# Scan and mixture-of-experts layer: batch 0's attention projections run in the free slots of the last scan step, with the q/k bias tile in the weight pool

A Trainium2 kernel in Tile, reviewed for correctness before it was run.

## The reference

~~~python
import numpy as np
import jax
import jax.numpy as jnp
def _softmax(x, axis=-1):
    return jax.nn.softmax(x, axis=axis)
def _gelu(x):
    return jax.nn.gelu(x, approximate=True)
def _silu(x):
    return jax.nn.silu(x)
def _sigmoid(x):
    return jax.nn.sigmoid(x)
def _layernorm(x, axis=-1, eps=1e-05):
    m = jnp.mean(x, axis=axis, keepdims=True)
    v = jnp.var(x, axis=axis, keepdims=True)
    return (x - m) / jnp.sqrt(v + eps)
def _scatter_add(tgt, idx, src, axis=0):
    return tgt.at[idx].add(src)
def _segment_sum(src, seg, n):
    return jax.ops.segment_sum(src, seg, n)
kernel_name = 'mk_seq_postln_d1_jaxref_r4_8a79c0'
def setup_inputs(seed: int=0):
    np.random.seed(seed)
    _w = jnp.asarray
    def _L0_attn_setup():
        import jax, jax.numpy as jnp
        import numpy as np
        from functools import partial
        B_, L_, H_, DIN_, K_, N_, R_ = (2, 512, 256, 512, 4, 16, 64)
        def _selective_scan(x, delta, A, Bm, Cm, D):
            dA = jnp.exp(jnp.einsum('bld,dn->bldn', delta, A))
            dBx = jnp.einsum('bld,bln->bldn', delta * x, Bm)
            b, l, d, n = dA.shape
            def step(z, inp):
                dA_t, dBx_t, c_t = inp
                z = dA_t * z + dBx_t
                y = jnp.einsum('bdn,bn->bd', z, c_t)
                return (z, y)
            z0 = jnp.zeros((b, d, n), x.dtype)
            _, ys = jax.lax.scan(step, z0, (jnp.moveaxis(dA, 1, 0), jnp.moveaxis(dBx, 1, 0), jnp.moveaxis(Cm, 1, 0)))
            y = jnp.moveaxis(ys, 0, 1)
            return y + x * D
        key = jax.random.key(seed)
        ks = jax.random.split(key, 9)
        s = lambda f: 1.0 / f ** 0.5
        A = jnp.tile(jnp.arange(1, N_ + 1, dtype=jnp.float32)[None, :], (DIN_, 1))
        return {'hidden_states': jax.random.normal(ks[0], (B_, L_, H_), jnp.float32), 'w_in': jax.random.normal(ks[1], (2 * DIN_, H_), jnp.float32) * s(H_), 'w_conv': jax.random.normal(ks[2], (DIN_, 1, K_), jnp.float32) * s(DIN_), 'w_xproj': jax.random.normal(ks[3], (R_ + 2 * N_, DIN_), jnp.float32) * s(DIN_), 'w_dt': jax.random.normal(ks[4], (DIN_, R_), jnp.float32) * s(R_), 'b_dt': jnp.zeros((DIN_,), jnp.float32), 'A_log': jnp.log(A), 'D': jnp.ones((DIN_,), jnp.float32), 'w_out': jax.random.normal(ks[5], (H_, DIN_), jnp.float32) * s(DIN_)}
    _L0_attn_in = _L0_attn_setup()
    def _L0_ffn_setup():
        import jax, jax.numpy as jnp
        import numpy as np
        NUM_HEADS = 16
        TOP_K = 2
        key = jax.random.key(seed)
        ks = jax.random.split(key, 5)
        B, S, D, E = (4, 512, 256, 8)
        scale = 0.02
        return {'x': jax.random.normal(ks[0], (B, S, D), dtype=jnp.float32), 'W_qkv': jax.random.normal(ks[1], (D, 3 * D), dtype=jnp.float32) * scale, 'b_qkv': jnp.zeros((3 * D,), dtype=jnp.float32), 'W_gate': jax.random.normal(ks[2], (D, E), dtype=jnp.float32) * scale, 'b_gate': jnp.zeros((E,), dtype=jnp.float32), 'W_experts': jax.random.normal(ks[3], (E, D, D), dtype=jnp.float32) * scale, 'b_experts': jnp.zeros((E, D), dtype=jnp.float32)}
    _L0_ffn_in = _L0_ffn_setup()
    _d = {'L0_attn_hidden_states': _L0_attn_in['hidden_states'], 'L0_attn_w_in': _L0_attn_in['w_in'], 'L0_attn_w_conv': _L0_attn_in['w_conv'], 'L0_attn_w_xproj': _L0_attn_in['w_xproj'], 'L0_attn_w_dt': _L0_attn_in['w_dt'], 'L0_attn_b_dt': _L0_attn_in['b_dt'], 'L0_attn_A_log': _L0_attn_in['A_log'], 'L0_attn_D': _L0_attn_in['D'], 'L0_attn_w_out': _L0_attn_in['w_out'], 'L0_ffn_W_qkv': _L0_ffn_in['W_qkv'], 'L0_ffn_b_qkv': _L0_ffn_in['b_qkv'], 'L0_ffn_W_gate': _L0_ffn_in['W_gate'], 'L0_ffn_b_gate': _L0_ffn_in['b_gate'], 'L0_ffn_W_experts': _L0_ffn_in['W_experts'], 'L0_ffn_b_experts': _L0_ffn_in['b_experts']}
    _x0 = _d['L0_attn_hidden_states']
    _d['L0_attn_hidden_states'] = jax.random.normal(jax.random.fold_in(jax.random.key(seed), 1), (8, 1024, 256), dtype=_x0.dtype)
    del _x0
    return _d
def reference(L0_attn_hidden_states, L0_attn_w_in, L0_attn_w_conv, L0_attn_w_xproj, L0_attn_w_dt, L0_attn_b_dt, L0_attn_A_log, L0_attn_D, L0_attn_w_out, L0_ffn_W_qkv, L0_ffn_b_qkv, L0_ffn_W_gate, L0_ffn_b_gate, L0_ffn_W_experts, L0_ffn_b_experts):
    def _L0_attn_ref(hidden_states, w_in, w_conv, w_xproj, w_dt, b_dt, A_log, D, w_out):
        import jax, jax.numpy as jnp
        import numpy as np
        from functools import partial
        B_, L_, H_, DIN_, K_, N_, R_ = (2, 512, 256, 512, 4, 16, 64)
        def _selective_scan(x, delta, A, Bm, Cm, D):
            dA = jnp.exp(jnp.einsum('bld,dn->bldn', delta, A))
            dBx = jnp.einsum('bld,bln->bldn', delta * x, Bm)
            b, l, d, n = dA.shape
            def step(z, inp):
                dA_t, dBx_t, c_t = inp
                z = dA_t * z + dBx_t
                y = jnp.einsum('bdn,bn->bd', z, c_t)
                return (z, y)
            z0 = jnp.zeros((b, d, n), x.dtype)
            _, ys = jax.lax.scan(step, z0, (jnp.moveaxis(dA, 1, 0), jnp.moveaxis(dBx, 1, 0), jnp.moveaxis(Cm, 1, 0)))
            y = jnp.moveaxis(ys, 0, 1)
            return y + x * D
        b, l, h = hidden_states.shape
        d_in, n = A_log.shape
        hs_res = hidden_states @ w_in.T
        hs, res = (hs_res[..., :d_in], hs_res[..., d_in:])
        xc = jnp.moveaxis(hs, 1, 2)
        xc = jax.lax.conv_general_dilated(xc, w_conv, window_strides=(1,), padding=[(K_ - 1, 0)], dimension_numbers=('NCH', 'OIH', 'NCH'), feature_group_count=d_in)
        hs = jax.nn.silu(jnp.moveaxis(xc, 1, 2))
        A = -jnp.exp(A_log)
        x_dbl = hs @ w_xproj.T
        dt, Bm, Cm = (x_dbl[..., :R_], x_dbl[..., R_:R_ + n], x_dbl[..., R_ + n:])
        delta = jax.nn.softplus(dt @ w_dt.T + b_dt)
        y = _selective_scan(hs, delta, A, Bm, Cm, D)
        y = y * jax.nn.silu(res)
        return y @ w_out.T
    def _L0_ffn_ref(x, W_qkv, b_qkv, W_gate, b_gate, W_experts, b_experts):
        import jax, jax.numpy as jnp
        import numpy as np
        NUM_HEADS = 16
        TOP_K = 2
        B, S, D = x.shape
        H = NUM_HEADS
        hd = D // H
        E = W_gate.shape[-1]
        qkv = (x @ W_qkv + b_qkv).reshape(B, S, 3, H, hd)
        q, k, v = (qkv[:, :, 0], qkv[:, :, 1], qkv[:, :, 2])
        attn = jnp.einsum('bqhd,bkhd->bhqk', q, k) / jnp.sqrt(jnp.asarray(hd, x.dtype))
        attn = jax.nn.softmax(attn, axis=-1)
        attn_out = jnp.einsum('bhqk,bkhd->bqhd', attn, v).reshape(B, S, D)
        gate = jax.nn.softmax(x @ W_gate + b_gate, axis=-1)
        top_g, top_i = jax.lax.top_k(gate, TOP_K)
        combine = jnp.sum(jax.nn.one_hot(top_i, E, dtype=x.dtype) * top_g[..., None], axis=2)
        expert_out = jnp.einsum('bsd,edf->bsef', x, W_experts) + b_experts
        moe_out = jnp.einsum('bsef,bse->bsf', expert_out, combine)
        return attn_out + moe_out
    x = L0_attn_hidden_states
    x = _layernorm(x + _L0_attn_ref(x, L0_attn_w_in, L0_attn_w_conv, L0_attn_w_xproj, L0_attn_w_dt, L0_attn_b_dt, L0_attn_A_log, L0_attn_D, L0_attn_w_out), axis=-1)
    x = _layernorm(x + _L0_ffn_ref(x, L0_ffn_W_qkv, L0_ffn_b_qkv, L0_ffn_W_gate, L0_ffn_b_gate, L0_ffn_W_experts, L0_ffn_b_experts), axis=-1)
    return x
_drawn_inputs = setup_inputs
def setup_inputs(seed=0):
    import zlib
    import numpy as np
    out = dict(_drawn_inputs(seed))
    spreads = {'L0_attn_b_dt': (0.0, 2.0),
     'L0_attn_D': (1.0, 0.6),
     'L0_ffn_b_qkv': (0.0, 0.1),
     'L0_ffn_b_gate': (0.0, 0.1),
     'L0_ffn_b_experts': (0.0, 0.329)}
    factors = {'L0_attn_w_xproj': 8.0,
     'L0_attn_w_dt': 8.0,
     'L0_attn_A_log': 28.819,
     'L0_ffn_W_qkv': 5.679}
    for name, (base, spread) in spreads.items():
        noise = np.random.default_rng([zlib.crc32(name.encode()), seed]).standard_normal(out[name].shape)
        drawn = base * np.exp(spread * noise) if base else spread * noise
        out[name] = jnp.asarray(drawn.astype(out[name].dtype))
    for name, factor in factors.items():
        out[name] = (out[name] * factor).astype(out[name].dtype)
    return out
~~~

## The kernel before

This version deadlocked:

~~~text
DeadlockException: Deadlock detected!
Tile lg_14_11374 (needed by I-11403, InstTensorCopy from kernel.py::281) is waiting for a slot of tag 'lg' of pool 's_1' (bufs=1); all of that tag's slots are held by bqk0_11134.
Tile ex_15_3_11440 (needed by I-11441, InstDMACopy from kernel.py::446) is waiting for a slot of tag 'ex' of pool 's_2' (bufs=2); all of that tag's slots are held by ex_15_1_11079, ex_15_2_11264.
Tile pv0_3_11460 (needed by I-11461, InstMatmult from kernel.py::380) is waiting for a slot of tag 'mm' of pool 's_psm' (bufs=3); all of that tag's slots are held by pg_14_11361, pq0_3_11395, pv0_2_11445.
If the tiles on a line above must be live at the same time, raise bufs= for their tag or give some of them another tag.
  line 842, in kernel: with tile.TileContext(nc) as tc:
~~~

~~~python
from contextlib import ExitStack
import concourse.bass as bass
import concourse.tile as tile
from concourse import mybir
from concourse._compat import with_exitstack
from concourse.masks import make_identity
F32 = mybir.dt.float32
F32R = mybir.dt.float32r
AF = mybir.ActivationFunctionType
ALU = mybir.AluOpType
AX = mybir.AxisListType
PSUM = bass.MemoryType.PSUM
DRAM = bass.MemoryType.DRAM
P = 128
H = 256
DIN = 512
NS = 16
R = 64
KC = 4
CH = DIN // P
HK = H // P
LT = 512
NH = 16
HD = 16
VW = HD + 1
NE = 8
EPS = 1e-5
def step(gen):
    if gen is not None:
        next(gen, None)
def drain(gen):
    if gen is not None:
        for _ in gen:
            pass
SLOTS = """
ph1 e12 ph2 e13 ph3 e14 e15 po0
po1 po2 po3 - - pc0 pc1 -
- - - yt0 yt1 pr0 pr1 pg
- - - - - pc2 pc3 -
- px0 px1 - e0 pd0 pd1 gt
- e1 bi0 e2 bi1 pd2 pd3 e3
- e4 e5 e6 - pr2 pr3 e7
- e8 e9 pt0 pt1 e10 e11 ph0
""".split()
@with_exitstack
def scan_moe_layer(
    ctx, tc, ident, x, w_in, w_conv, w_x, w_dt, b_dt, a_log, d_skip, w_out, sel, rep,
    w_gate, b_gate, w_exp, b_exp, acc, x2T, w_qkv, b_qk, qk0, v0,
):
    nc = tc.nc
    NB, L, _ = x.shape
    NSTEP = L // LT
    TT = LT // P
    NM, NR, ND = 4, 4, 32
    ORDER = (0, 2, 1, 3)
    wp = ctx.enter_context(tc.tile_pool(name="s_w", bufs=1))
    p1 = ctx.enter_context(tc.tile_pool(name="s_1", bufs=1))
    p2 = ctx.enter_context(tc.tile_pool(name="s_2", bufs=2))
    p5 = ctx.enter_context(tc.tile_pool(name="s_5", bufs=5))
    p6 = ctx.enter_context(tc.tile_pool(name="s_6", bufs=6))
    ps_y = ctx.enter_context(tc.tile_pool(name="s_psy", bufs=1, space=PSUM))
    ps_a = ctx.enter_context(tc.tile_pool(name="s_psa", bufs=3, space=PSUM))
    ps_b = ctx.enter_context(tc.tile_pool(name="s_psb", bufs=1, space=PSUM))
    ps_m = ctx.enter_context(tc.tile_pool(name="s_psm", bufs=3, space=PSUM))
    dp = ctx.enter_context(tc.tile_pool(name="s_dram", bufs=2, space=DRAM))
    steps = [(b, s) for b in range(NB) for s in range(NSTEP)]
    NSTEPS, QUADS = len(steps), CH * 4
    K = NSTEPS * QUADS
    work = [{} for _ in steps]
    quads = {}
    def load_x(i, tag):
        b, s = steps[i]
        pool = p1 if tag == "xp" else p2
        t = work[i][tag] = pool.tile([P, TT, H], F32, tag=tag, name=f"{tag}_{b}_{s}")
        nc.sync.dma_start(t, x[b, s * LT : (s + 1) * LT, :].rearrange("(t p) h -> p t h", p=P))
    load_x(0, "xp")
    wi = wp.tile([P, HK, 2 * DIN], F32, name="wi")
    nc.sync.dma_start(wi, w_in.rearrange("(k p) d -> p k d", p=P))
    wc = wp.tile([P, CH, NR], F32, name="wc")
    nc.sync.dma_start(wc, w_conv)
    sl = wp.tile([P, ND], F32, name="sl")
    nc.sync.dma_start(sl, sel)
    wx = wp.tile([P, CH, R + 48], F32, name="wx")
    nc.vector.memset(wx, 0.0)
    wxr = w_x.rearrange("(c p) r -> p c r", p=P)
    nc.sync.dma_start(wx[:, :, 0 : R + NS], wxr[:, :, 0 : R + NS])
    nc.sync.dma_start(wx[:, :, R + 32 : R + 48], wxr[:, :, R + NS : R + 2 * NS])
    wd = wp.tile([R, DIN], F32, name="wd")
    nc.sync.dma_start(wd, w_dt)
    bd = wp.tile([P, CH], F32, name="bd")
    nc.sync.dma_start(bd, b_dt)
    dd = wp.tile([P, CH], F32, name="dd")
    nc.sync.dma_start(dd, d_skip)
    am = wp.tile([P, CH, 4, NR], F32, name="am")
    nc.sync.dma_start(am.rearrange("p c g r -> p (c g r)"), a_log)
    wo = wp.tile([P, CH, H], F32, name="wo")
    nc.sync.dma_start(wo, w_out.rearrange("(c p) h -> p c h", p=P))
    rp = wp.tile([R + NS, 2, P], F32, name="rp")
    nc.sync.dma_start(rp[R : R + NS].rearrange("n g p -> n (g p)"), rep)
    cw = wp.tile([P, CH, NR, ND], F32, name="cw")
    for c in range(CH):
        for r in range(NR):
            nc.vector.tensor_scalar_mul(cw[:, c, r, :], sl, wc[:, c, r : r + 1])
    amf = am.rearrange("p c g r -> p (c g r)")
    nc.scalar.activation(amf, amf, AF.Exp)
    nc.vector.tensor_scalar_mul(amf, amf, -1.0)
    dg = wp.tile([P, CH, P], F32, name="dg")
    for c in range(CH):
        nc.vector.tensor_scalar_mul(dg[:, c, :], ident, dd[:, c : c + 1])
    half = wp.tile([P, TT], F32, name="half")
    nc.gpsimd.memset(half, -0.5)
    zero = wp.tile([P, KC - 1], F32, name="zero")
    nc.gpsimd.memset(zero, 0.0)
    wg = wp.tile([P, HK, NE], F32, name="wg")
    nc.sync.dma_start(wg, w_gate.rearrange("(k p) e -> p k e", p=P))
    bg = wp.tile([1, NE], F32, name="bg")
    nc.sync.dma_start(bg, b_gate.unsqueeze(0))
    one = wp.tile([1, P], F32, name="one")
    nc.gpsimd.memset(one, 1.0)
    be = wp.tile([NE, H], F32, name="be")
    nc.sync.dma_start(be, b_exp)
    we = wp.tile([P, HK, NE, H], F32, name="we")
    lower = wp.tile([P, NE, NE], F32, name="lower")
    nc.gpsimd.memset(lower, 1.0)
    nc.gpsimd.affine_select(
        out=lower, in_=lower, compare_op=ALU.is_gt, fill=0.0, base=0,
        pattern=[[1, NE], [-1, NE]], channel_multiplier=0,
    )
    state = wp.tile([P, CH, 4, NR], F32, name="state")
    def bank(name):
        return ps_m.tile([P, LT], F32, tag="mm", name=name)
    def transposed(name, xt, k):
        pt = bank(name)
        for t in range(TT):
            nc.tensor.transpose(pt[:, t * P : (t + 1) * P], xt[:, t, k * P : (k + 1) * P], ident)
        return pt
    def unit_pt(i, k):
        o = work[i]
        pt = transposed(f"pt_{i}_{k}", o["xp"], k)
        if k == 0:
            o["xT"] = p1.tile([P, HK, LT], F32, tag="xT", name=f"xT_{i}")
        yield 2, lambda: nc.scalar.copy(o["xT"][:, k, :], pt)
    def project(name, i, col):
        pr = bank(name)
        for k in range(HK):
            nc.tensor.matmul(pr, wi[:, k, col : col + P], work[i]["xT"][:, k, :], start=(k == 0), stop=(k == HK - 1))
        return pr
    def load_taps(i, c):
        b, s = steps[i]
        t = work[i]["hx", c] = p2.tile([P, NR, LT], F32, tag="hx", name=f"hx_{i}_{c}")
        src = work[i]["hd", c].rearrange("(r d) t -> d r t", d=ND)
        for k in range(KC):
            nc.sync.dma_start(t[ND * k : ND * k + ND], src[:, :, s * LT + k : s * LT + k + LT])
    def unit_ph(i, c):
        b, s = steps[i]
        o = work[i]
        ph = project(f"ph_{i}_{c}", i, c * P)
        hd = work[i - 1]["hd", c] if s else dp.tile([P, KC - 1 + L], F32, tag=f"hd{c}", name=f"hd_{b}_{c}")
        o["hd", c] = hd
        def read():
            hs = p2.tile([P, LT], F32, tag="hs", name=f"hs_{i}_{c}")
            nc.scalar.copy(hs, ph)
            if s == 0:
                nc.sync.dma_start(hd[:, 0 : KC - 1], zero)
            nc.sync.dma_start(hd[:, KC - 1 + s * LT : KC - 1 + (s + 1) * LT], hs)
            if c < 2:
                load_taps(i, c)
        yield 2, read
    def unit_pc(i, c):
        o = work[i]
        pc = o["pc", c] = bank(f"pc_{i}_{c}")
        hx = o.pop(("hx", c))
        for r in range(NR):
            nc.tensor.matmul(pc[ND * r : ND * r + ND, :], cw[:, c, r, :], hx[:, r, :], start=True, stop=True)
        if c < 2:
            load_taps(i, c + 2)
        def read():
            for d in (c - 1, c):
                o["u", d] = p6.tile([P, LT], F32, tag="u", name=f"u_{i}_{d}")
                nc.scalar.activation(o["u", d], o.pop(("pc", d)), AF.Silu)
        if c % 2:
            yield 2, read
    def unit_px(i, j):
        o = work[i]
        if j == 0:
            o["px"] = bank(f"px_{i}")
        px = o["px"]
        for c in (2 * j, 2 * j + 1):
            nc.tensor.matmul(px[: R + 48, :], wx[:, c, :], o["u", c], start=(c == 0), stop=(c == CH - 1))
        def read():
            xd = o["xd"] = p2.tile([R + 48, LT], F32, tag="xd", name=f"xd_{i}")
            nc.scalar.copy(xd, px[: R + 48, :])
            bc = o["bc"] = dp.tile([2, NS, LT], F32, tag="bc", name=f"bc_{i}")
            for a in range(2):
                nc.sync.dma_start(bc[a], xd[R + 32 * a : R + 32 * a + NS, :])
        if j:
            yield 2, read
    def unit_pd(i, c):
        o = work[i]
        pd = o["pd", c] = bank(f"pd_{i}_{c}")
        nc.tensor.matmul(pd, wd[:, c * P : (c + 1) * P], o["xd"][0:R, :], start=True, stop=True)
        def read():
            for d in (c - 1, c):
                du = p2.tile([P, 2, LT], F32, tag="du", name=f"du_{i}_{d}")
                nc.scalar.activation(du[:, 0, :], o.pop(("pd", d)), AF.Softplus, bias=bd[:, d : d + 1])
                nc.gpsimd.tensor_mul(du[:, 1, :], du[:, 0, :], o["u", d])
                dl = o["dl", d] = dp.tile([P, 2, LT], F32, tag=f"dl{d}", name=f"dl_{i}_{d}")
                nc.sync.dma_start(dl, du)
        if c % 2:
            yield 2, read
    def unit_pr(i, c):
        o = work[i]
        o["pr", c] = project(f"pr_{i}_{c}", i, DIN + c * P)
        if c == 0:
            o["g"] = p2.tile([P, CH, LT], F32, tag="g", name=f"g_{i}")
        def read():
            for d in (c - 1, c):
                nc.scalar.activation(o["g"][:, d, :], o.pop(("pr", d)), AF.Silu)
        if c % 2:
            yield 2, read
    def unit_po(i, t):
        o = work[i]
        xt = o["xf"]
        if t == 0:
            for key, shape in (("mv", [P, TT, 2]), ("rs", [P, TT]), ("nm", [P, TT])):
                o[key] = p1.tile(shape, F32, tag=f"ln_{key}", name=f"{key}_s{i}")
        mv, rs, nm = o["mv"], o["rs"], o["nm"]
        po = bank(f"po_{i}_{t}")
        for c in range(CH):
            nc.tensor.matmul(
                po[:, 0:H], o["g"][:, c, t * P : (t + 1) * P], wo[:, c, :], start=(c == 0), stop=(c == CH - 1)
            )
        def read():
            nc.vector.tensor_add(xt[:, t, :], po[:, 0:H], xt[:, t, :])
            st = p2.tile([P, 6], F32, tag="ln_st", name=f"st_s{i}_{t}")
            nc.vector.bn_stats(st, xt[:, t, :])
            nc.vector.bn_aggr(mv[:, t, :], st)
        def scale():
            nc.gpsimd.tensor_scalar_add(rs, mv[:, :, 1], EPS)
            nc.gpsimd.tensor_tensor(rs, rs, half, ALU.pow)
            nc.gpsimd.tensor_mul(nm, mv[:, :, 0], rs)
            nc.gpsimd.tensor_scalar_mul(nm, nm, -1.0)
        def apply():
            for j in (t - 1, t):
                nc.scalar.activation(xt[:, j, :], xt[:, j, :], AF.Identity, bias=nm[:, j : j + 1], scale=rs[:, j : j + 1])
        yield 2, read
        if t == TT - 1:
            yield 2, scale
        if t % 2:
            yield 9 - t // 2, apply
    def unit_yt(i, k):
        b, s = steps[i]
        o = work[i]
        pt = transposed(f"yt_{i}_{k}", o["xf"], k)
        if k == 0:
            o["yT"] = p1.tile([P, HK, LT], F32, tag="yT", name=f"yT_{i}")
        def read():
            nc.scalar.copy(o["yT"][:, k, :], pt)
            if k == HK - 1:
                nc.sync.dma_start(x2T[b][:, :, s * LT : (s + 1) * LT], o["yT"])
        yield 2, read
    def unit_pg(i, _):
        o = work[i]
        pg = bank(f"pg_{i}")[:, 0 : TT * NE].rearrange("p (t e) -> p t e", e=NE)
        for t in range(TT):
            for k in range(HK):
                nc.tensor.matmul(
                    pg[:, t, :], o["yT"][:, k, t * P : (t + 1) * P], wg[:, k, :], start=(k == 0), stop=False
                )
            nc.tensor.matmul(pg[:, t, :], one, bg, start=False, stop=True)
        full = [P, TT, NE, NE]
        lg = p1.tile([P, TT, NE], F32, tag="lg", name=f"lg_{i}")
        mx = p1.tile([P, TT], F32, tag="gmx", name=f"gmx_{i}")
        ex = p1.tile([P, TT, NE], F32, tag="gex", name=f"gex_{i}")
        sm = p1.tile([P, TT, 1], F32, tag="gsm", name=f"gsm_{i}")
        pairs = p1.tile([P, 2] + full[1:], F32, tag="gp", name=f"gp_{i}")
        gt, eq = pairs[:, 0], pairs[:, 1]
        rk = p1.tile([P, TT, NE], F32, tag="grk", name=f"grk_{i}")
        cb = o["cb"] = p1.tile([P, TT, NE], F32, tag="gcb", name=f"gcb_{i}")
        def logits():
            nc.scalar.copy(lg, pg)
            nc.vector.tensor_reduce(mx, pg, AX.X, ALU.max, negate=True)
        def compare():
            for t in range(TT):
                nc.scalar.activation(ex[:, t, :], pg[:, t, :], AF.Exp, bias=mx[:, t : t + 1], accum_out=sm[:, t, :])
            other = lg.unsqueeze(2).to_broadcast(full)
            own = pg.unsqueeze(3).to_broadcast(full)
            nc.vector.tensor_tensor(gt, other, own, ALU.is_gt)
            nc.vector.tensor_tensor(eq, other, own, ALU.is_equal)
        def ties():
            nc.vector.reciprocal(sm, sm)
            nc.gpsimd.tensor_mul(eq, eq, lower.unsqueeze(1).to_broadcast(full))
            nc.gpsimd.tensor_add(gt, gt, eq)
        def rank():
            nc.vector.tensor_reduce(rk, gt, AX.X, ALU.add)
        def chosen():
            nc.gpsimd.tensor_scalar(rk, rk, 1.5, None, ALU.is_lt)
            nc.gpsimd.tensor_mul(ex, ex, sm.to_broadcast([P, TT, NE]))
            nc.gpsimd.tensor_mul(cb, rk, ex)
        yield 2, logits
        yield 3, compare
        yield 4, ties
        yield 8, rank
        yield 9, chosen
    def unit_gt(i, _):
        o = work[i]
        pc = bank(f"pgt_{i}")
        for t in range(TT):
            nc.tensor.matmul(pc[:NE, t * P : (t + 1) * P], o["cb"][:, t, :], ident, start=True, stop=True)
        def read():
            o["cT"] = p1.tile([NE, LT], F32, tag="gp", name=f"gcT_{i}")
            nc.scalar.copy(o["cT"], pc[:NE, :])
        yield 2, read
    def unit_bi(i, t2):
        o = work[i]
        pe = bank(f"pbi_{i}_{t2}").rearrange("p (e f) -> p e f", e=2)
        for j in range(2):
            t = 2 * t2 + j
            nc.tensor.matmul(pe[:, j, :], o["cT"][:, t * P : (t + 1) * P], be, start=True, stop=True)
        xt = o["xf"][:, 2 * t2 : 2 * t2 + 2, :]
        yield 2, lambda: nc.vector.tensor_add(xt, pe, xt)
    def unit_e(i, n):
        b, s = steps[i]
        o = work[i]
        t, e2 = divmod(n, NE // 2)
        xt = o["xf"]
        pe = bank(f"pe_{i}_{n}")
        for k in range(HK):
            nc.tensor.matmul(
                pe, o["yT"][:, k, t * P : (t + 1) * P],
                we[:, k, 2 * e2 : 2 * e2 + 2, :].rearrange("p e f -> p (e f)"),
                start=(k == 0), stop=(k == HK - 1),
            )
        def read():
            for j in range(2):
                e = 2 * e2 + j
                nc.vector.scalar_tensor_tensor(
                    xt[:, t, :], pe[:, j * H : (j + 1) * H], o["cb"][:, t, e : e + 1], xt[:, t, :], ALU.mult, ALU.add
                )
            if n == 2 * NE - 1:
                nc.sync.dma_start(acc[b][s * LT : (s + 1) * LT, :].rearrange("(t p) h -> p t h", p=P), xt)
        yield 2, read
    last = {}
    def load_last(h):
        if h == 0:
            last["wr"] = p2.tile([P, HK, 3 * H], F32, tag="hx", name="wr0")
            nc.sync.dma_start(last["wr"], w_qkv.rearrange("(k p) f -> p k f", p=P))
            last["bqk"] = p1.tile([P, 2, HK], F32, tag="lg", name="bqk0")
            nc.sync.dma_start(last["bqk"], b_qk)
            last["va"] = p2.tile([P, TT, VW * NH], F32, tag="hx", name="va0")
            nc.gpsimd.memset(last["va"], 1.0)
        last["xT", h] = p1.tile([P, HK, LT], F32, tag=("xT", "xp")[h], name=f"xT0_{h}")
        nc.sync.dma_start(last["xT", h], x2T[0][:, :, h * LT : (h + 1) * LT])
    def unit_q(n):
        h, j = divmod(n, 4)
        c, a = divmod(j, 2)
        pq = bank(f"pq0_{n}")
        for k in range(HK):
            nc.tensor.matmul(
                pq, last["wr"][:, k, a * H + c * P : a * H + (c + 1) * P], last["xT", h][:, k, :],
                start=(k == 0), stop=(k == HK - 1),
            )
        def read():
            hl = p2.tile([P, 2, LT], F32R, tag="du", name=f"hl0_{n}")
            bias = last["bqk"][:, a, c : c + 1]
            nc.scalar.activation(hl[:, 0, :], pq, AF.Identity, bias=bias)
            nc.vector.scalar_tensor_tensor(
                hl[:, 1, :], pq, bias, hl[:, 0, :].bitcast(F32), ALU.add, ALU.subtract
            )
            for i in range(2):
                dst = qk0[c][a, :, :, i, :] if a == 0 else qk0[c][a, :, i, :, :]
                nc.sync.dma_start(dst[:, :, h * LT : (h + 1) * LT], hl.bitcast(F32))
        yield 2, read
    def unit_v(n):
        h, t2 = divmod(n, 2)
        pv = bank(f"pv0_{n}").rearrange("p (t f) -> p t f", t=2)
        for j in range(2):
            t = 2 * t2 + j
            for k in range(HK):
                nc.tensor.matmul(
                    pv[:, j, :], last["xT", h][:, k, t * P : (t + 1) * P], last["wr"][:, k, 2 * H :],
                    start=(k == 0), stop=(k == HK - 1),
                )
        def read():
            va = last["va"]
            for j in range(2):
                nc.scalar.copy(
                    va[:, 2 * t2 + j, :].rearrange("p (h d) -> p h d", d=VW)[:, :, 0:HD],
                    pv[:, j, :].rearrange("p (h d) -> p h d", d=HD),
                )
            if t2 == 1:
                nc.sync.dma_start(v0[:, h * TT : (h + 1) * TT, :], va)
        yield 2, read
    LAST = {13: "v0", 14: "v1", 20: "q0", 21: "q1", 22: "q2", 24: "q3", 29: "v2", 31: "v3", 33: "q4", 35: "q5", 38: "q6", 43: "q7"}
    ahead = {"pt": unit_pt, "ph": unit_ph, "pc": unit_pc, "px": unit_px, "pd": unit_pd, "pr": unit_pr}
    behind = {"po": unit_po, "yt": unit_yt, "pg": unit_pg, "gt": unit_gt, "bi": unit_bi, "e": unit_e}
    due = {}
    def slot(t):
        i, j = divmod(t, len(SLOTS))
        if j == 8 and 0 < i + 2 < NSTEPS:
            load_x(i + 2, "xp")
        if j == 2 and 0 < i <= NSTEPS:
            load_x(i - 1, "xf")
        for read in due.pop(t, ()):
            read()
        name = SLOTS[j].rstrip("0123456789")
        n = int(SLOTS[j][len(name) :] or 0)
        reads = ()
        if i == NSTEPS - 1:
            if j in (2, 4):
                load_last(j // 2 - 1)
            if name in ahead or name == "-":
                key = LAST.get(j, "")
                reads = unit_q(int(key[1:])) if key[:1] == "q" else unit_v(int(key[1:])) if key else ()
                name = ""
        if name in ahead:
            m = i + 2 if name in ("pt", "ph") and j >= 56 else i + 1
            if 0 <= m < NSTEPS:
                reads = ahead[name](m, n)
        elif name in behind:
            m = i - 2 if name == "e" and j < 16 else i - 1
            if 0 <= m < NSTEPS:
                reads = behind[name](m, n)
        for later, read in reads:
            due.setdefault(t + later, []).append(read)
    def place(k):
        i, cj = divmod(k, QUADS)
        c, j = divmod(cj, 4)
        return i, c, ORDER[j], work[i]
    def copy_b(k):
        i, c, g, o = place(k)
        pb = quads["b", k] = ps_b.tile([P, LT], F32, tag="pb", name=f"pb_{k}")
        nc.tensor.matmul(pb, rp[R : R + NS, g, :], o["xd"][R : R + NS, :], start=True, stop=True)
    def load_bc(i, g):
        o = work[i]
        for a, tag in ((0, "bt"), (1, "ct")):
            if a == 1 or g > 1:
                t = o[tag, g] = p1.tile([P, LT], F32, tag=f"{tag}{g}", name=f"{tag}_{i}_{g}")
                for m in range(NM):
                    row = o["bc"][a, 4 * m + g : 4 * m + g + 1]
                    nc.sync.dma_start(t[ND * m : ND * m + ND], row.to_broadcast([ND, LT]))
    def load_chunk(i, c):
        t = work[i]["ex", c] = p2.tile([P, NR, 2, LT], F32, tag="ex", name=f"ex_{i}_{c}")
        src = work[i].pop(("dl", c)).rearrange("(r d) a t -> d r (a t)", d=ND)
        for m in range(NM):
            nc.sync.dma_start(t[ND * m : ND * m + ND].rearrange("d r a t -> d r (a t)"), src)
    def exp(n):
        k, r = divmod(n, NR)
        if k >= K:
            return
        i, c, g, o = place(k)
        da = quads[k, r] = ps_a.tile([P, LT], F32, tag="da", name=f"da_{n}")
        nc.scalar.activation(da, o["ex", c][:, r, 0, :], AF.Exp, scale=am[:, c, g, r : r + 1])
    def times_b(k):
        if k >= K:
            return
        i, c, g, o = place(k)
        t = quads[k] = p5.tile([P, NR, LT], F32, tag="dz", name=f"dz_{k}")
        full = [P, NR, LT]
        if g < 2:
            nc.vector.tensor_mul(t, o["ex", c][:, :, 1, :], quads.pop(("b", k)).unsqueeze(1).to_broadcast(full))
        else:
            nc.gpsimd.tensor_mul(t, o["ex", c][:, :, 1, :], o["bt", g].unsqueeze(1).to_broadcast(full))
    def times_c(k):
        i, c, g, o = place(k)
        t = quads[k]
        nc.gpsimd.tensor_mul(t, t, o["ct", g].unsqueeze(1).to_broadcast([P, NR, LT]))
    def sum_states(k):
        i, c, g, o = place(k)
        if g == ORDER[0]:
            y = o["y"] = ps_y.tile([P, LT], F32, tag="y", name=f"y_{i}_{c}")
            nc.tensor.matmul(y, dg[:, c, :], o.pop(("u", c)), start=True, stop=True)
        y, t = o["y"], quads.pop(k)
        for r in range(NR):
            nc.tensor.matmul(
                y[ND * r : ND * r + ND, :], sl, t[:, r, :], start=False, stop=True, skip_group_check=True
            )
    def gate(k):
        i, c, g, o = place(k)
        if g == ORDER[-1]:
            nc.vector.tensor_mul(o["g"][:, c, :], o["y"], o["g"][:, c, :])
    eng = mybir.EngineType
    with tc.manual_schedule(engines={eng.PE, eng.Activation, eng.DVE, eng.Pool}):
        for t in range(-len(SLOTS) - 8, 0):
            slot(t)
        load_chunk(0, 0)
        for g in ORDER:
            load_bc(0, g)
        load_chunk(0, 1)
        for k in range(HK):
            nc.sync.dma_start(we[:, k], w_exp[:, k * P : (k + 1) * P, :].rearrange("e p f -> p e f"))
        copy_b(0)
        times_b(0)
        copy_b(2)
        times_b(1)
        exp(0)
        exp(1)
        for k in range(K + 2):
            i, cj = divmod(k, QUADS)
            if cj > 12 and i + 1 < NSTEPS:
                load_bc(i + 1, ORDER[cj - 13])
            if cj == 0 and 0 < i < NSTEPS:
                load_bc(i, ORDER[3])
            for r in range(NR):
                if k < K:
                    _, c, g, _ = place(k)
                    da, t = quads.pop((k, r)), quads[k]
                    nc.vector.tensor_tensor_scan(
                        t[:, r, :], da, t[:, r, :],
                        0.0 if steps[i][1] == 0 else state[:, c, g, r : r + 1], ALU.mult, ALU.add,
                    )
                    exp(NR * k + r + 2)
                if r == 0 and 0 <= k - 2 < K:
                    sum_states(k - 2)
                if r == 1:
                    times_b(k + 2)
                    if cj % 4 == 3 and k // 4 + 2 < CH * NSTEPS:
                        load_chunk(*divmod(k // 4 + 2, CH))
                if r == 2 and 0 <= k - 2 < K:
                    gate(k - 2)
                if r == 3:
                    if k % 2 == 0 and k + 4 < K:
                        copy_b(k + 4)
                    if k < K:
                        if steps[i][1] + 1 < NSTEP:
                            nc.scalar.copy(state[:, c, g, :], quads[k][:, :, LT - 1])
                        times_c(k)
                slot(NR * k + r)
        for t in range(NR * (K + 2), len(SLOTS) * (NSTEPS + 1) + 18):
            slot(t)
@with_exitstack
def attention_layer(ctx, tc, ident, acc_in, x2T, w_qkv, b_qk, b_v, qk0, v0, out):
    nc = tc.nc
    NB = len(acc_in)
    S = acc_in[0].shape[0]
    NT = S // P
    QB = 512
    NQ = S // QB
    TQ = QB // P
    NP = NH // 2
    HC = P // HD
    KS = 4 * HD
    RING = 3
    LEAD = 24
    TILES = 2 * NT
    PIECES = 24
    wp = ctx.enter_context(tc.tile_pool(name="a_w", bufs=1))
    p1 = ctx.enter_context(tc.tile_pool(name="a_1", bufs=1))
    p2 = ctx.enter_context(tc.tile_pool(name="a_2", bufs=2))
    p3 = ctx.enter_context(tc.tile_pool(name="a_3", bufs=3))
    p5 = ctx.enter_context(tc.tile_pool(name="a_5", bufs=5))
    ps_s = ctx.enter_context(tc.tile_pool(name="a_pss", bufs=3, space=PSUM))
    ps_a = ctx.enter_context(tc.tile_pool(name="a_psa", bufs=1, space=PSUM))
    ps_m = ctx.enter_context(tc.tile_pool(name="a_psm", bufs=1, space=PSUM))
    dp = ctx.enter_context(tc.tile_pool(name="a_dram", bufs=2, space=DRAM))
    wr = wp.tile([P, HK, 3 * H], F32, name="wr")
    nc.sync.dma_start(wr, w_qkv.rearrange("(k p) f -> p k f", p=P))
    bqk = wp.tile([P, 2, H // P], F32, name="bqk")
    nc.sync.dma_start(bqk, b_qk)
    bv = wp.tile([P, H], F32, name="bv")
    nc.sync.dma_start(bv, b_v.partition_broadcast(P))
    half = wp.tile([P, NT], F32, name="ahalf")
    nc.gpsimd.memset(half, -0.5)
    vaug = []
    for i in range(2):
        t = wp.tile([P, NT, NH * VW + 32 - VW], F32, name=f"vaug{i}")
        nc.gpsimd.memset(t, 1.0)
        vaug.append(t)
    qmx, kmx, qst, kst = [], [], [], []
    for i in range(RING):
        qmx.append(wp.tile([P, S], F32R, name=f"qmx{i}"))
        kmx.append(wp.tile([P, S], F32R, name=f"kmx{i}"))
        qst.append(wp.tile([KS + 2, 2, S], F32R, name=f"qst{i}"))
        t = wp.tile([KS + 2, 2, S], F32R, name=f"kst{i}")
        nc.gpsimd.memset(t[KS : KS + 2].bitcast(F32), 1.0)
        kst.append(t)
    def prep(b, o):
        acc = p2.tile([P, NT, H], F32, tag="acc", name=f"acc_{b}")
        nc.sync.dma_start(acc, acc_in[b].rearrange("(t p) h -> p t h", p=P))
        o["acc"] = acc
        va = o["v"] = vaug[b % 2]
        if b == 0:
            o["d"] = qk0
            nc.sync.dma_start(va[:, :, 0 : NH * VW], v0)
            for t in range(NT):
                vh = va[:, t, 0 : NH * VW].rearrange("p (h d) -> p h d", d=VW)[:, :, 0:HD]
                nc.gpsimd.tensor_add(vh, vh, bv.rearrange("p (h d) -> p h d", d=HD))
            return
        xT = p2.tile([P, HK, S], F32, tag="xT", name=f"axT_{b}")
        nc.sync.dma_start(xT, x2T[b])
        yield
        yield
        o["d"] = []
        for c in range(H // P):
            d = dp.tile([2, P, 2, 2, S], F32, tag=f"qk{c}", name=f"qk_{b}_{c}")
            o["d"].append(d)
            for a in range(2):
                for q in range(NQ):
                    pq = ps_m.tile([P, QB], F32, tag="mm", name=f"pq_{b}_{c}_{a}_{q}")
                    for k in range(HK):
                        nc.tensor.matmul(
                            pq, wr[:, k, a * H + c * P : a * H + (c + 1) * P], xT[:, k, q * QB : (q + 1) * QB],
                            start=(k == 0), stop=(k == HK - 1),
                        )
                    hl = p3.tile([P, 2, QB], F32R, tag="hl", name=f"hl_{b}_{c}_{a}_{q}")
                    nc.scalar.activation(hl[:, 0, :], pq, AF.Identity, bias=bqk[:, a, c : c + 1])
                    nc.vector.scalar_tensor_tensor(
                        hl[:, 1, :], pq, bqk[:, a, c : c + 1], hl[:, 0, :].bitcast(F32), ALU.add, ALU.subtract
                    )
                    for i in range(2):
                        dst = d[a, :, :, i, :] if a == 0 else d[a, :, i, :, :]
                        nc.sync.dma_start(dst[:, :, q * QB : (q + 1) * QB], hl.bitcast(F32))
                    yield
        for t2 in range(NT // 2):
            pv = ps_m.tile([P, 2, H], F32, tag="mm", name=f"pv_{b}_{t2}")
            for j in range(2):
                t = 2 * t2 + j
                for k in range(HK):
                    nc.tensor.matmul(
                        pv[:, j, :], xT[:, k, t * P : (t + 1) * P], wr[:, k, 2 * H :],
                        start=(k == 0), stop=(k == HK - 1),
                    )
            for j in range(2):
                nc.vector.tensor_add(
                    va[:, 2 * t2 + j, 0 : NH * VW].rearrange("p (h d) -> p h d", d=VW)[:, :, 0:HD],
                    pv[:, j, :].rearrange("p (h d) -> p h d", d=HD), bv.rearrange("p (h d) -> p h d", d=HD),
                )
            yield
    pairs = [(b, p) for b in range(NB) for p in range(NP)]
    work = [{} for _ in range(NB)]
    def rows_of(i, a):
        b, p = pairs[i]
        c, r = divmod(2 * p, HC)
        return work[b]["d"][c][a, HD * r : HD * r + 2 * HD].rearrange("d i j s -> (d i j) s")
    def load_max(i):
        if i < len(pairs):
            for a, t in ((0, qmx[i % RING]), (1, kmx[i % RING])):
                nc.sync.dma_start(t.bitcast(F32), rows_of(i, a))
    def load_pair(i):
        if i < len(pairs):
            for a, t in ((0, qst[i % RING]), (1, kst[i % RING])):
                for hh in range(2):
                    nc.sync.dma_start(t[0:KS, hh, :].bitcast(F32), rows_of(i, a)[KS * hh : KS * hh + KS])
    def maxima():
        def insert(i, mn):
            pt = ps_m.tile([P, P], F32, tag="mm", name=f"pm_{i}")
            nc.tensor.transpose(pt[:TILES, :], mn, ident)
            mr = p2.tile([TILES, 2, P], F32R, tag="mr", name=f"mr_{i}")
            nc.scalar.copy(mr[:, 0, :], pt[:TILES, :])
            nc.vector.tensor_sub(mr[:, 1, :], pt[:TILES, :], mr[:, 0, :].bitcast(F32))
            for hh in range(2):
                for l in range(2):
                    nc.sync.dma_start(
                        qst[i % RING][KS + l : KS + l + 1, hh, :].bitcast(F32),
                        mr[hh * NT : (hh + 1) * NT, l, :].bitcast(F32),
                    )
        mn = None
        for i, (b, p) in enumerate(pairs):
            qt_, kt_ = qmx[i % RING], kmx[i % RING]
            mh = p2.tile([P, 2, NT, NQ], F32, tag="mh", name=f"mh_{b}_{p}")
            for t in range(NT):
                for kh in range(NQ):
                    s = ps_s.tile([P, 2, QB], F32, tag="s", name=f"sm_{b}_{p}_{t}_{kh}")
                    for hh in range(2):
                        rows = slice(KS * hh, KS * hh + KS)
                        nc.tensor.matmul(
                            s[:, hh, :], qt_[rows, t * P : (t + 1) * P], kt_[rows, kh * QB : (kh + 1) * QB],
                            start=True, stop=True,
                        )
                    nc.vector.tensor_reduce(mh[:, :, t, kh], s, AX.X, ALU.max)
                    if i and t == 1 and kh == 0:
                        insert(i - 1, mn)
                    yield
            mn = p2.tile([P, TILES], F32, tag="mn", name=f"mn_{b}_{p}")
            nc.vector.tensor_reduce(mn.rearrange("p (h t) -> p h t", h=2), mh, AX.X, ALU.max, negate=True)
            load_max(i + RING)
        yield
        insert(i, mn)
        yield
    live = {}
    def score(n):
        i, m = divmod(n, TILES)
        kt, hh = divmod(m, 2)
        qt_, kt_ = qst[i % RING], kst[i % RING]
        s = ps_s.tile([P, S], F32, tag="s", name=f"sc_{i}_{kt}_{hh}")
        for q in range(NQ):
            cols = slice(q * QB, (q + 1) * QB)
            nc.tensor.matmul(s[:, cols], kt_[:, hh, kt * P : (kt + 1) * P], qt_[:, hh, cols], start=True, stop=True)
        e = live[n] = p5.tile([P, S], F32, tag="es", name=f"es_{i}_{kt}_{hh}")
        nc.scalar.activation(e, s, AF.Exp, scale=HD**-0.5)
        if m == TILES - 1:
            load_pair(i + RING)
    def weigh(n):
        i, m = divmod(n, TILES)
        kt = m // 2
        b, p = pairs[i]
        va = work[b]["v"]
        if kt == 0:
            live["av"] = ps_a.tile([P, QB], F32, tag="av", name=f"av_{i}")
        av = live["av"]
        es = [live.pop(n), live.pop(n + 1)]
        for q in range(NQ):
            for hh in range(2):
                j, h = 2 * q + hh, 2 * p + hh
                nc.tensor.matmul(
                    av[32 * j : 32 * j + 32, :], va[:, kt, VW * h : VW * h + 32],
                    es[hh][:, q * QB : (q + 1) * QB], start=(kt == 0), stop=(kt == NT - 1),
                )
        if kt == NT - 1:
            avs = live["avs"] = p2.tile([P, QB], F32, tag="avs", name=f"avs_{i}")
            nc.scalar.copy(avs, av)
    def collect(i):
        b, p = pairs[i]
        avs, acc = live.pop("avs"), work[b]["acc"]
        pt = ps_m.tile([P, TQ, NQ, 2, 32], F32, tag="mm", name=f"pa_{i}")
        for t in range(TQ):
            nc.tensor.transpose(
                pt[:, t].rearrange("p q h s -> p (q h s)"), avs[:, t * P : (t + 1) * P], ident
            )
        rc = p2.tile([P, TQ, NQ, 2, 1], F32, tag="rc", name=f"rc_{i}")
        nc.vector.reciprocal(rc, pt[:, :, :, :, HD : HD + 1])
        ot = p2.tile([P, NQ, TQ, 2, HD], F32, tag="ot", name=f"ot_{i}")
        for q in range(NQ):
            nc.vector.tensor_mul(
                ot[:, q], pt[:, :, q, :, 0:HD], rc[:, :, q].to_broadcast([P, TQ, 2, HD])
            )
        dst = acc[:, :, 2 * HD * p : 2 * HD * (p + 1)]
        nc.gpsimd.tensor_add(dst, dst, ot.rearrange("p q t h d -> p (q t) (h d)"))
    def normalize(b):
        acc = work[b]["acc"]
        mv = p2.tile([P, NT, 2], F32, tag="ln_mv", name=f"mv_a{b}")
        for t in range(NT):
            st = p2.tile([P, 6], F32, tag="ln_st", name=f"st_a{b}_{t}")
            nc.vector.bn_stats(st, acc[:, t, :])
            nc.vector.bn_aggr(mv[:, t, :], st)
            if t % 2:
                yield
        ve = p2.tile([P, NT], F32, tag="ln_ve", name=f"ve_a{b}")
        nc.vector.tensor_scalar_add(ve, mv[:, :, 1], EPS)
        rs = p2.tile([P, NT], F32, tag="ln_rs", name=f"rs_a{b}")
        nc.gpsimd.tensor_tensor(rs, ve, half, ALU.pow)
        yield
        yield
        for t in range(NT):
            nc.vector.tensor_scalar(
                acc[:, t, :], acc[:, t, :], mv[:, t, 0:1], rs[:, t : t + 1], ALU.subtract, ALU.mult
            )
            if t % 2:
                yield
        nc.sync.dma_start(out[b].rearrange("(t p) h -> p t h", p=P), acc)
    drain(prep(0, work[0]))
    for i in range(RING):
        load_max(i)
        load_pair(i)
    ALL = TILES * len(pairs)
    PER = TILES * NP
    eng = mybir.EngineType
    with tc.manual_schedule(engines={eng.PE, eng.Activation, eng.DVE, eng.Pool}):
        mx = maxima()
        gens, due = [prep(1, work[1])], 0.0
        for n in range(LEAD):
            step(mx)
            if n % 2 == 0:
                step(gens[0])
        for n in range(ALL + 7):
            b, m = divmod(n, PER)
            if m == 8 and 0 < b < NB - 1:
                gens.append(prep(b + 1, work[b + 1]))
            if m == PER - LEAD - 2:
                while gens:
                    drain(gens.pop(0))
            due += PIECES / (PER - LEAD - 12)
            step(mx)
            if n % 2 == 0 and 0 <= n - 4 < ALL:
                weigh(n - 4)
            if n < ALL:
                score(n)
            done = (n - 6) // TILES - 1
            if (n - 6) % TILES == 0 and 0 <= done < len(pairs):
                collect(done)
                if done % NP == NP - 1:
                    gens.insert(0, normalize(done // NP))
            elif gens and due >= 1.0:
                due = min(due - 1.0, 1.0)
                if next(gens[0], gens) is gens:
                    gens.pop(0)
        while gens:
            drain(gens.pop(0))
@with_exitstack
def tile_kernel(
    ctx: ExitStack, tc, x, w_in, w_conv, w_x, w_dt, b_dt, a_log, d_skip, w_out, sel, rep,
    w_qkv, b_qk, b_v, w_gate, b_gate, w_exp, b_exp, out,
):
    nc = tc.nc
    cpool = ctx.enter_context(tc.tile_pool(name="const", bufs=1))
    dpool = ctx.enter_context(tc.tile_pool(name="x2", bufs=1, space=DRAM))
    ident = cpool.tile([P, P], F32, name="ident")
    make_identity(nc, ident)
    NB, L, _ = x.shape
    acc = [dpool.tile([L, H], F32, tag=f"acc_{b}", name=f"acc_d{b}") for b in range(NB)]
    x2T = [dpool.tile([P, HK, L], F32, tag=f"x2T_{b}", name=f"x2T_d{b}") for b in range(NB)]
    qk0 = [dpool.tile([2, P, 2, 2, L], F32, tag=f"qk0_{c}", name=f"qk0_{c}") for c in range(H // P)]
    v0 = dpool.tile([P, L // P, NH * (HD + 1)], F32, name="v0")
    scan_moe_layer(
        tc, ident, x, w_in, w_conv, w_x, w_dt, b_dt, a_log, d_skip, w_out, sel, rep,
        w_gate, b_gate, w_exp, b_exp, acc, x2T, w_qkv, b_qk, qk0, v0,
    )
    attention_layer(tc, ident, acc, x2T, w_qkv, b_qk, b_v, qk0, v0, out)
def kernel(**inputs):
    import numpy as np
    import concourse.bacc as bacc
    from concourse.bass_utils import run_bass_kernel_spmd
    i = {k.removeprefix("L0_attn_").removeprefix("L0_ffn_"): np.asarray(v) for k, v in inputs.items()}
    b_qkv = i["b_qkv"]
    laid = {
        "x": i["hidden_states"],
        "w_in": i["w_in"].T,
        "w_conv": i["w_conv"].reshape(CH, 4, 32, KC).transpose(3, 2, 0, 1).reshape(P, CH, 4),
        "w_x": i["w_xproj"].T,
        "w_dt": i["w_dt"].T,
        "b_dt": i["b_dt"].reshape(CH, P).T,
        "a_log": i["A_log"].reshape(CH, 4, 32, 4, 4).transpose(3, 2, 0, 4, 1).reshape(P, CH * 16),
        "d_skip": i["D"].reshape(CH, P).T,
        "w_out": i["w_out"].T,
        "sel": np.tile(np.eye(32, dtype=np.float32), (4, 1)),
        "rep": np.repeat(np.eye(NS, dtype=np.float32).reshape(NS, 4, 4)[:, :, :2].transpose(0, 2, 1), 32, axis=2).reshape(NS, 2 * P),
        "w_qkv": i["W_qkv"],
        "b_qk": b_qkv[: 2 * H].reshape(2, H // P, P).transpose(2, 0, 1),
        "b_v": b_qkv[2 * H :],
        "w_gate": i["W_gate"],
        "b_gate": i["b_gate"],
        "w_exp": i["W_experts"],
        "b_exp": i["b_experts"],
    }
    nc = bacc.Bacc("TRN2", target_bir_lowering=False, num_devices=1)
    arrays, args = {}, []
    for name, a in laid.items():
        a = np.ascontiguousarray(a)
        arrays[f"in_{name}"] = a
        args.append(nc.dram_tensor(f"in_{name}", a.shape, mybir.dt.from_np(a.dtype), kind="ExternalInput").ap())
    out = nc.dram_tensor("out_0", laid["x"].shape, F32, kind="ExternalOutput").ap()
    with tile.TileContext(nc) as tc:
        tile_kernel(tc, *args, out)
    r = run_bass_kernel_spmd(nc, [arrays], core_ids=[0])
    return r.results[0]["out_0"]
~~~

## The change

The scan layer fills its last step, which has no further step to prepare, with batch 0's q, k and v projections. The results go to DRAM tiles `qk0` and `v0`, so that the attention layer can start without projecting batch 0 itself. The q/k bias needed by these units now has its own tile in the single-buffer weight pool instead of sharing the `lg` tag with the router's logits. The router of step 14 can then take its `lg` slot while the projections are still running.

~~~diff
--- before.py
+++ after.py
@@ -344,9 +344,9 @@
     def load_last(h):
         if h == 0:
             last["wr"] = p2.tile([P, HK, 3 * H], F32, tag="hx", name="wr0")
             nc.sync.dma_start(last["wr"], w_qkv.rearrange("(k p) f -> p k f", p=P))
-            last["bqk"] = p1.tile([P, 2, HK], F32, tag="lg", name="bqk0")
+            last["bqk"] = wp.tile([P, 2, HK], F32, name="bqk0")
             nc.sync.dma_start(last["bqk"], b_qk)
             last["va"] = p2.tile([P, TT, VW * NH], F32, tag="hx", name="va0")
             nc.gpsimd.memset(last["va"], 1.0)
         last["xT", h] = p1.tile([P, HK, LT], F32, tag=("xT", "xp")[h], name=f"xT0_{h}")
~~~

## The check

The check is the build for the chip, then a run in the instruction-level simulator with its race detector on. The run must end, and the outputs must be finite and agree with the reference within bounds. The ways it can end:

A. it passes
B. a data race: two accesses to the same memory (SBUF, PSUM or DRAM) that nothing orders, a PSUM bank conflict among them
C. a semaphore race: a wait that different increments can meet, or an increment or clear that is not ordered with a wait and can change what the wait sees
D. deadlock or hang: instructions wait on each other for ever, whether the build finds the cycle, the simulator stops, or the run times out
E. NaN or inf turns up in an output or on the way
F. wrong values: finite, but they differ from the reference by more than the check allows
G. a read of memory that was never written or still holds another tile's data, or an access out of bounds
H. the build refuses the kernel: no space, an operand or instruction that the hardware rules do not allow, or a check of the builder such as low-precision accumulation
I. the chip stops the program with an error

## The review, before the run

**The reported cycle.** `bqk0` held the only `lg` slot from step 15, j=2. `lg_14` is created by `pg` at j=23, and later `unit_q` reads on the same in-order engines still need `bqk0`. With `wp.tile([P, 2, HK], F32, name="bqk0")` the tag carries only `lg_14` and then `lg_15`. The `ex` and `mm` lines of the message follow from the blocked `logits`, so they clear too.

**Space.** A sum of the scan pools gives about 211.6 kB per partition including `ident`, against about 208 KiB usable (the Trainium skill's SBUF page). The new tile adds 32 bytes after padding, so it fits. PSUM is 1+3+1+3 = 8 banks, unchanged.

**Other borrowed tags.**
- `xT`: the last use of `xT_15` is `pr3` at step 14, j=54. Safe.
- `xp`: the last use is `pt1` at step 13, j=60. Safe.
- `hx`: `hx_15_2` and `hx_15_3` end at step 14, j=38. `wr0` (6 KiB) and `va0` fit the two 8 KiB slots. Safe.
- `du`: `hl0_n` alternates over two slots, freed by its DMAs. Safe.
- `mm`: at j=24 the live banks are `pg` and `pq0_3`, and at j=39 `pq0_6` and `pgt`. Never more than three.
- `va0`: the second half's copies wait for the first half's DMA, and the memset ones in column HD survive. Safe.

**Does every projection unit run?** This place deserves the least trust. A unit is issued only under `if name in ahead or name == "-":`, followed by `key = LAST.get(j, "")`. Each key of `LAST` must therefore name a slot that is `-` or an ahead unit. With eight names per row of `SLOTS`:
- 13 `pc0`, 14 `pc1`, 21 `pr0`, 22 `pr1`, 24 `-`, 29 `pc2`, 31 `-`, 33 `px0`, 35 `-`, 38 `pd1`: all issue.
- 20 is `yt1`, because row 2 is `- - - yt0 yt1 pr0 pr1 pg`. `yt` is in `behind`, so `q0` is never issued.
- 43 is `e2`, because row 5 is `- e1 bi0 e2 bi1 pd2 pd3 e3`. `q7` is never issued.

The deadlock message confirms the first. Numbering every tile and instruction from `ex_15_2_11264` lands exactly on `pg_14_11361` only if `q0` contributes nothing. Its bank, two matmuls and five read-side items would shift the number by eight.

**Consequence.** `q0` is h=0, c=0, a=0, so `qk0[0][0, ..., 0:512]` has no writer. `q7` is h=1, c=1, a=1, so `qk0[1][1, ..., 512:1024]` has none either. `prep(0)` sets `o["d"] = qk0` and returns without projecting.

`load_max(0)` and `load_pair(0)` then copy `rows_of(0, 0)`, all 1024 columns, into `qmx[0]` and `qst[0]`. `q4` writes the other half of that region, so the read has some writer and a dependency check by tile will not object.

The simulator's never-written DRAM is NaN. Scores for queries 0–511 of heads 0–7 become NaN. For heads 8–15, keys 512–1023 are NaN, so every query's softmax sum is NaN. `collect` adds both into `acc`, and `normalize` spreads them over each row of batch 0.

**Ordering elsewhere.** The `qk0` and `v0` writes that do happen precede the loads through tile dependencies. `vaug0` receives the whole of `v0` before `bv` is added. No race was found.

**E against G.** The cause is an unwritten read. The memory belongs to its own tile and is NaN-filled, so the likely first symptom is a NaN in the attention data or the output. A refused read is the second candidate.

Chances: A 4%, B 2%, C 1%, D 6%, E 60%, F 3%, G 22%, H 1%, I 1%.

Forecast: E

## The result

The version produced NaN or inf.

~~~text
NonfiniteError: qk0_0_81 has 65536 nan elements, 50%
~~~

## The repair

A later version passed the same check. Against the failing version:

~~~diff
--- before.py
+++ after.py
@@ -391,7 +391,7 @@
             if t2 == 1:
                 nc.sync.dma_start(v0[:, h * TT : (h + 1) * TT, :], va)
         yield 2, read
-    LAST = {13: "v0", 14: "v1", 20: "q0", 21: "q1", 22: "q2", 24: "q3", 29: "v2", 31: "v3", 33: "q4", 35: "q5", 38: "q6", 43: "q7"}
+    LAST = {13: "v0", 15: "v1", 17: "q0", 21: "q1", 24: "q2", 25: "q3", 28: "v2", 30: "v3", 33: "q4", 35: "q5", 38: "q6", 45: "q7"}
     ahead = {"pt": unit_pt, "ph": unit_ph, "pc": unit_pc, "px": unit_px, "pd": unit_pd, "pr": unit_pr}
     behind = {"po": unit_po, "yt": unit_yt, "pg": unit_pg, "gt": unit_gt, "bi": unit_bi, "e": unit_e}
     due = {}
~~~

## Why

**The fault.** Two entries of `LAST` name slots at which `slot` never looks the table up:

`LAST = {13: "v0", 14: "v1", 20: "q0", ... 43: "q7"}` (shortened here)

The lookup `key = LAST.get(j, "")` stands under `if name in ahead or name == "-":`. A key therefore works only if its entry in `SLOTS` is `-` or one of `pt`, `ph`, `pc`, `px`, `pd`, `pr`.

`SLOTS` has eight names per row. Row 2, `- - - yt0 yt1 pr0 pr1 pg`, covers slots 16 to 23, so slot 20 is `yt1`. Row 5, `- e1 bi0 e2 bi1 pd2 pd3 e3`, covers 40 to 47, so slot 43 is `e2`. Both names are in `behind`. Their own units run, the table is not consulted, and `q0` and `q7` are dropped without complaint. The other ten keys land on `-` or on an ahead name.

**From there to the message.** `unit_q(0)` has h=0, c=0, a=0. It alone writes `qk0[0]` at a=0, columns 0 to 511. `prep(0)` sets `o["d"] = qk0` and returns without projecting, so nothing fills the gap.

One `load_max` DMA on the q side reads 32 rows x 2 x 2 x 1024 columns, which is 131,072 elements. Columns 0 to 511 of all of them were never written, and the simulator fills such memory with NaN. That gives 65,536 elements and 50%, exactly the reported figures. A `load_pair` DMA reads only 65,536 elements in all, so it does not fit. The k side (a=1) of `qk0[0]` is complete through `q1` and `q5`.

In code order `load_max(0)` comes first. `load_max(1)`, `load_max(2)` and, later, `load_max(3)` read the same c=0 tile with the same counts, so the message alone does not tell the four apart.

**What the change did.** The diff moves only `bqk0`. `LAST` is the same line in the deadlocking version, so the fault was already there. The build stopped at the deadlock, and curing the deadlock let the run reach the read.

**The repair.** Two entries cure the NaN: `17: "q0"` (slot 17 is `-`) and `45: "q7"` (slot 45 is `pd2`, an ahead name). With them all twelve units are issued, so every part of `qk0` and `v0` has a writer. This supplies the missing data and does not merely quiet the check.

The other five moves (`v1` 14 to 15, `q2` 22 to 24, `q3` 24 to 25, `v2` 29 to 28, `v3` 31 to 30) go from a slot that already worked to another that works. They have no part in the NaN.

**Not settled.** The message shows only the loss of `q0`. That of `q7`, which leaves `qk0[1]` at a=1 without columns 512 to 1023, follows from the code and appears in no run above. Whether moving `q0` and `q7` alone would pass is not run.

## On a chip

Yes: the code gives those parts of `qk0` no writer on any machine, so batch 0's attention would be computed in part from whatever the DRAM held, and the result would be wrong, finite or not. This rests on the code; nothing shown says what unwritten DRAM holds on a chip or that the chip would report it.

## The review in hindsight

The review named the right cause and the right letter. The deciding step was to turn each key of `LAST` into a name in `SLOTS` by counting eight per row, and to hold that name against `if name in ahead or name == "-":`. That gave "`q0` is never issued" and "`q7` is never issued".

It then followed the missing writer to `load_max(0)` reading `rows_of(0, 0)`, "all 1024 columns". A 131,072-element read that is half NaN is what the tool reported. Working out that count beforehand would have foretold the figures, but its absence is no error.

Its check against the deadlock message holds up. Counting every tile and instruction from `ex_15_2_11264` through slots 13 to 23 arrives at `pg_14_11361` with nothing for `q0`. The eight items of `q0` would have come before `pg` and shifted the number.

It also put E ahead of G, rightly: the memory is a DRAM tile, read as float32, and is NaN-filled, so the non-finite check fires. One slot in its list of borrowed tags is off: the last use of `hx_15_2` and `hx_15_3` is `pc3` at step 14, j=30, not j=38. The tag is safe either way, and the forecast is not affected.

## What to carry to other kernels

When a table keyed by slot number is read only under a condition, check every key against that condition by counting positions, because a key that fails it drops its work silently. Where a later stage skips its own computation and relies on such work, list each region it reads and name the unit that writes it. After a deadlock is repaired, review the code that the build had not yet let run, since an older fault there can be the next to show.
